# A change to a kernel

A Trainium2 kernel in raw Bass. Each change is traced through the code before it is run; then its result is given, and at the end why.

## The inputs

From the reference program:

~~~python
kernel_name = 'mk_dlrm_tower_d1_rec_r8_09a21f'
~~~

The reference program's inputs, by name, type and shape:

~~~text
dense_ctx: float32 [1024, 16]
ids: int32 [1024, 32]
tbl_0: float32 [1000, 64]
tbl_1: float32 [1000, 64]
tbl_2: float32 [12500, 64]
tbl_3: float32 [1250, 64]
tbl_4: float32 [125000, 64]
tbl_5: float32 [125000, 64]
tbl_6: float32 [1000, 64]
tbl_7: float32 [1250, 64]
tbl_8: float32 [125000, 64]
tbl_9: float32 [1000, 64]
tbl_10: float32 [12500, 64]
tbl_11: float32 [12500, 64]
tbl_12: float32 [1000, 64]
tbl_13: float32 [1250, 64]
tbl_14: float32 [1250, 64]
tbl_15: float32 [1250, 64]
tbl_16: float32 [12500, 64]
tbl_17: float32 [12500, 64]
tbl_18: float32 [1250, 64]
tbl_19: float32 [1000, 64]
tbl_20: float32 [1250, 64]
tbl_21: float32 [12500, 64]
tbl_22: float32 [12500, 64]
tbl_23: float32 [1000, 64]
tbl_24: float32 [1250, 64]
tbl_25: float32 [1250, 64]
tbl_26: float32 [12500, 64]
tbl_27: float32 [1000, 64]
tbl_28: float32 [1000, 64]
tbl_29: float32 [1000, 64]
tbl_30: float32 [1000, 64]
tbl_31: float32 [1000, 64]
W_top1: float32 [512, 512]
b_top1: float32 [512]
W_top2: float32 [512, 256]
b_top2: float32 [256]
W_top3: float32 [256, 1]
L0_rec_W: float32 [496, 64, 64]
~~~

## The kernel

This version passes the check below. Lines that stand in the diff are not repeated here, as marked.

~~~python
from contextlib import ExitStack
import numpy as np
import concourse.bass as bass
# ... lines 4 to 182 stand in the diff
                        a, pairs, odd = first_pair(i), F - 1 - i, i % 2
                        column = w_base(m) + 1 + odd
# ... lines 185 to 395 stand in the diff
                    layer3(n)
def kernel(**inputs):
    import concourse.bacc as _bacc
    from concourse.bass_utils import run_bass_kernel_spmd as _run
    nc = _bacc.Bacc("TRN2", target_bir_lowering=False, num_devices=1)
    arrays = {}
    def given(name, a):
        a = np.ascontiguousarray(a)
        arrays[f"in_{name}_dram"] = a
        return nc.dram_tensor(f"in_{name}_dram", a.shape, mybir.dt.from_np(a.dtype), kind="ExternalInput").ap()
    tables = [given(f"tbl_{f}", inputs[f"tbl_{f}"]) for f in range(F)]
    args = [given(n, inputs[n]) for n in ("L0_rec_W", "W_top1", "b_top1", "W_top2", "b_top2", "W_top3")]
    ctx_and_ids = [given(n, inputs[n]) for n in ("dense_ctx", "ids")]
    index = given("w1_rows", w1_rows())
    out = nc.dram_tensor("out_0_dram", (B, 1), F32, kind="ExternalOutput").ap()
    dlrm_tower(nc, *ctx_and_ids, tables, *args, index, out)
    r = _run(nc, [arrays], core_ids=[0])
    return r.results[0]["out_0_dram"]
~~~

## The check

Each version is built for the chip and then run in the instruction-level simulator with its race detector on. The run must end, and the outputs must be finite and agree with the reference within bounds. A version can fail by a data race, a semaphore race, a deadlock, NaN or inf, wrong values, a read of memory that it has not written, or a refusal by the build. The simulator fills memory that was never written with NaN and refuses most reads of bytes that still belong to an earlier tile.

## Change 1, to the kernel above

~~~diff
--- before.py
+++ after.py
@@ -4,179 +4,221 @@
 from concourse import mybir
 ALU = mybir.AluOpType
 ACT = mybir.ActivationFunctionType
+AX = mybir.AxisListType
 F32 = mybir.dt.float32
 P = 128
 B = 1024
 F = 32
 D = 64
 FP = F // 2
-HB = 512
-HALVES = B // HB
-BT = HB // P
+BANK = 512
+QB = 256
+QUARTERS = B // QB
+QT = QB // P
+TILES = B // P
 NPAIR = F * (F - 1) // 2
 NCTX = 16
-STEPS = FP * HALVES
-UNITS = 2 * NPAIR // 4 + FP // 2
-CHUNK = 64
-CHUNKS = UNITS // CHUNK
+CHUNKS = 4
+SUMS = 64
 H1, H2 = 512, 256
-MLP_BANKS = H1 // P + H2 // P + 1
+MLP_SUMS = H1 // P + H2 // P + 1
 RING = 3
-REDUCE_LAG = 2
+LAG = 2
 TURN = 8
-PRODS = 8
-DIAGS = 2
-GATHERS = 4
-X_SLOTS = 24
-X_AHEAD = 2
-MLP_STEPS = (2, 3, 4)
+COLUMN_PRODS = 7
+ROW_PRODS = 4
+BATCHES = {0: [1, 1, 1, 1, 2, 2, 2, 2, 2, 2]}
+X_AHEAD = {0: 2}
+MLP_STEPS = {"zT": 2, "layer1": 4, "layer2": 5, "layer3": 6}
 def first_pair(i):
     return sum(F - 1 - a for a in range(i))
-def step_of(g):
-    return g // FP, FP - 1 - g % FP
+def pair(i, j):
+    return first_pair(i) + j - i - 1
 def w_base(m):
     return sum(F - 2 * a for a in range(m))
 W_COLUMNS = w_base(FP)
-def groups_of_step(m):
-    return [m] + list(range(FP - 1, m, -1))
-def row_fields():
-    rows = []
-    for g in range(FP):
-        m = step_of(g)[1]
-        for k in groups_of_step(m):
-            if k == m:
-                rows.append((NPAIR + m, first_pair(2 * m)))
-            else:
-                for i in (2 * m, 2 * m + 1):
-                    a = first_pair(i) + 2 * k - i - 1
-                    rows.append((a, a + 1))
-    return rows
-def z_row(u):
-    return 32 * (u % 4) + 2 * (u % CHUNK // 4)
+def row_chunks(m):
+    return [] if m > 11 else [12, 8] if m == 1 else [12, 7] if m == 0 else [12]
+def column_groups(m):
+    return [k for k in range(m + 1, FP) if not any(c <= k < c + 4 for c in row_chunks(m))]
+ROW_UNITS = [(m, c) for m in range(FP - 1, -1, -1) for c in row_chunks(m)]
+def merged(a, b):
+    placed = [((i + 0.5) / len(c), x) for c in (a, b) for i, x in enumerate(c)]
+    return [x for _, x in sorted(placed, key=lambda p: p[0])]
+def make_work():
+    work, begin = [], {}
+    for q in range(QUARTERS):
+        single = None
+        for m in range(FP - 1, -1, -1):
+            begin[q, m] = len(work)
+            ks = column_groups(m)
+            columns = []
+            if len(ks) % 2:
+                if single is None:
+                    single = (m, ks[-1])
+                else:
+                    columns.append(("columns", q, (single, (m, ks[-1]))))
+                    single = None
+                ks = ks[:-1]
+            columns += [("columns", q, ((m, k), (m, k + 1))) for k in reversed(ks[::2])]
+            rows = [("rows", q, QT * q + t, m, c) for c in row_chunks(m) for t in range(QT)]
+            if m % 8 == 0:
+                rows.insert(0, ("own", q, m))
+            if (q, m) == (QUARTERS - 1, 0):
+                work += rows + columns
+                continue
+            work += merged(rows, columns)
+    return work, begin
+def column_slots():
+    return [w[2] for w in make_work()[0] if w[:2] == ("columns", 0)]
+def z_row(v):
+    return 32 * (v % 4) + 2 * (v % SUMS // 4)
 def w1_rows():
     index = np.zeros((P, CHUNKS), np.int32)
-    for u, (a, b) in enumerate(row_fields()):
-        index[z_row(u), u // CHUNK] = a
-        index[z_row(u) + 1, u // CHUNK] = b
+    for a, slot in enumerate(column_slots()):
+        for half, (m, k) in enumerate(slot):
+            for odd in (0, 1):
+                for j in (0, 1):
+                    index[z_row(2 * a + odd) + j, half] = pair(2 * m + odd, 2 * k + j)
+    of = np.zeros(2 * P, np.int32)
+    for n, (m, c) in enumerate(ROW_UNITS):
+        for odd in (0, 1):
+            for j in range(8):
+                of[16 * n + 8 * odd + j] = pair(2 * m + odd, 2 * c + j)
+    for m in range(FP):
+        of[16 * len(ROW_UNITS) + m] = pair(2 * m, 2 * m + 1)
+    of[2 * P - NCTX:] = NPAIR + np.arange(NCTX)
+    index[:, 2:] = of.reshape(2, P).T
     return index
 def make_plan():
-    groups, units = [], []
-    for g in range(STEPS):
-        for k in groups_of_step(step_of(g)[1]):
-            for j in range(1 if k == step_of(g)[1] else 2):
-                units.append((len(groups), j))
-            groups.append((g, k, len(units) - (1 if k == step_of(g)[1] else 2)))
-    first = [next(G for G, x in enumerate(groups) if x[0] == g) for g in range(STEPS)] + [len(groups)]
-    before = [[] for _ in groups]
-    before[0].append(("transpose", 0))
-    for g in range(1, STEPS):
-        before[max(first[g - 1], first[g] - X_AHEAD)].append(("transpose", g))
-    plan, done = [("context", h) for h in range(HALVES)], 0
-    def reduce_up_to(n):
-        nonlocal done
-        while done < n:
-            plan.append(("reduce", done))
-            done += 1
-    for G, (g, k, u) in enumerate(groups):
-        h, m = step_of(g)
-        if k == m and g >= DIAGS:
-            reduce_up_to(groups[first[g - DIAGS]][2] + 1)
-        if k == m and h and g % FP in MLP_STEPS:
-            reduce_up_to(len(units) // HALVES)
-            n = MLP_STEPS.index(g % FP) + 1
-            plan += [("layer1_early", 0)] * (n == 1) + [(f"layer{n}", 0)]
-        plan += before[G]
-        plan.append(("project", G))
-        ready = groups[max(G + 1 - REDUCE_LAG, 0)][2]
-        if ready - done >= TURN:
-            reduce_up_to(done + TURN)
-    plan.append(("layer1_early", HALVES - 1))
-    reduce_up_to(len(units))
-    plan += [(f"layer{n}", HALVES - 1) for n in (1, 2, 3)]
-    return plan, groups, units
+    work, begin = make_work()
+    batches, at = [], {}
+    for q in range(QUARTERS):
+        m = FP
+        for n in BATCHES.get(q, [2] * (FP // 2)):
+            fields = list(range(m - 1, m - 1 - n, -1))
+            m -= n
+            at.setdefault(max(begin[q, fields[0]] - X_AHEAD.get(q, 6), 0), []).append(len(batches))
+            batches.append((q, fields))
+    slots = [w for w, x in enumerate(work) if x[0] == "columns"]
+    plan, sums = [], 0
+    stages = {begin[q, FP - 1 - step]: (what, q - 1) for q in range(1, QUARTERS) for what, step in MLP_STEPS.items()}
+    def sum_up_to(n):
+        nonlocal sums
+        while sums < n:
+            plan.append(("sum", sums))
+            sums += 1
+    for w, x in enumerate(work):
+        plan += [("x", n) for n in at.get(w, [])]
+        if w in stages:
+            plan.append(stages[w])
+        plan.append(("work", w))
+        if w and work[w - 1][0] != "columns":
+            plan.append(("rowsum", w - 1))
+        ready = 2 * sum(s <= w - LAG for s in slots)
+        if ready - sums >= TURN:
+            sum_up_to(sums + TURN)
+    plan += [("zT", QUARTERS - 1), ("early", QUARTERS - 1)]
+    sum_up_to(2 * len(slots))
+    plan += [(f"layer{n}", QUARTERS - 1) for n in (1, 2, 3)]
+    return plan, work, batches
 def dlrm_tower(nc, dense_ctx, ids, tables, W, W1, b1, W2, b2, W3, w1_index, out):
-    plan, groups, units = make_plan()
+    plan, work, batches = make_plan()
     ctx = ExitStack()
     with ctx:
         def sb(name, shape, dt=F32):
             return ctx.enter_context(nc.sbuf_tensor(name, shape, dt))
         def sem(name):
             return ctx.enter_context(nc.semaphore(name))
-        ids_sb = sb("ids_sb", [P, HALVES * BT, F], mybir.dt.int32)
+        ids_sb = sb("ids_sb", [P, TILES, F], mybir.dt.int32)
         w1_index_sb = sb("w1_index_sb", [P, CHUNKS], mybir.dt.int32)
-        context_rows = sb("context_rows", [P, HALVES * BT, NCTX])
-        gathered = sb("gathered", [P, GATHERS, BT, 2, D])
+        rows = sb("rows", [P, 2 * QT, F * D])
         w_sb = sb("w_sb", [P, W_COLUMNS, D])
-        X = sb("X", [P, X_SLOTS, HB])
-        products = sb("products", [P, PRODS, 2, HB])
-        diagonal = sb("diagonal", [P, HALVES, DIAGS, HB])
+        X = sb("X", [P, 2 * FP, QB])
+        column_products = sb("column_products", [P, COLUMN_PRODS, 2, BANK])
+        row_products = sb("row_products", [P, ROW_PRODS, 2, BANK])
         ident = sb("ident", [P, P])
         ones_window = sb("ones_window", [P, 62])
-        diag_window = sb("diag_window", [P, FP, 62])
-        z = sb("z", [P, CHUNKS, HB])
-        h1 = sb("h1", [P, H1 // P, HB])
-        h2 = sb("h2", [P, H2 // P, HB])
+        z_nat = sb("z_nat", [P, 2 * QT, 2 * P])
+        z = sb("z", [P, CHUNKS, QB])
+        h1 = sb("h1", [P, H1 // P, QB])
+        h2 = sb("h2", [P, H2 // P, QB])
+        y = sb("y", [1, QB])
         w1_sb = sb("w1_sb", [P, CHUNKS, H1])
         w2_sb = sb("w2_sb", [P, H1 // P, H2])
         w3_sb = sb("w3_sb", [P, H2 // P])
         b1_sb = sb("b1_sb", [P, H1 // P])
         b2_sb = sb("b2_sb", [P, H2 // P])
-        y = h1[0:1, 0, :]
-        left = ctx.enter_context(nc.psum_tensor("left", [P, RING, 2, HB], F32))
-        xT = ctx.enter_context(nc.psum_tensor("xT", [P, HB], F32))
-        z_sum = ctx.enter_context(nc.psum_tensor("z_sum", [P, HB], F32))
+        left = ctx.enter_context(nc.psum_tensor("left", [P, RING, 2, BANK], F32))
+        turned = ctx.enter_context(nc.psum_tensor("turned", [P, BANK], F32))
+        z_sum = ctx.enter_context(nc.psum_tensor("z_sum", [P, BANK], F32))
         ids_loaded = sem("ids_loaded")
         index_loaded = sem("index_loaded")
-        context_loaded = sem("context_loaded")
+        context_loaded = [sem(f"context_loaded{b}") for b in (0, 1)]
         w1_loaded = sem("w1_loaded")
         mlp_loaded = sem("mlp_loaded")
         w_loaded = [sem(f"w_loaded{m}") for m in range(FP)]
-        rows_gathered = [sem(f"rows_gathered{r}") for r in range(GATHERS)]
-        constants_zeroed = sem("constants_zeroed")
+        rows_gathered = [[sem(f"rows_gathered{b}_{m}") for m in range(FP)] for b in (0, 1)]
+        ident_zeroed = sem("ident_zeroed")
         ident_ready = sem("ident_ready")
-        windows_ready = sem("windows_ready")
-        diagonal_zeroed = sem("diagonal_zeroed")
-        w_zeroed = sem("w_zeroed")
+        window_ready = sem("window_ready")
         transposed = sem("transposed")
-        context_placed = sem("context_placed")
-        x_copied = sem("x_copied")
+        copied = sem("copied")
         projected = sem("projected")
         multiplied = sem("multiplied")
-        reduced = sem("reduced")
+        dve_summed = sem("dve_summed")
+        act_summed = sem("act_summed")
+        summed = sem("summed")
         z_copied = sem("z_copied")
         layer_summed = sem("layer_summed")
         layer_copied = sem("layer_copied")
         y_stored = sem("y_stored")
         slot, freed, use, mlp_banks = {}, [], 0, 0
+        begun = set()
+        turn = {}
         for what, n in plan:
-            if what == "project":
+            if what == "work":
                 slot[what, n] = use
                 freed.append((multiplied, n + 1))
                 use += 1
-            elif what in ("layer1_early", "layer2", "layer3"):
-                for piece in range(2 if what == "layer1_early" else 1):
-                    slot[what.removesuffix("_early"), n, piece] = use
-                    mlp_banks += 1 if what == "layer3" else 2
+            elif what in ("x", "zT"):
+                turn[what, n] = len(turn)
+            elif what in ("early", "layer1", "layer2", "layer3") and ("layer1" if what == "early" else what, n) not in begun:
+                name = "layer1" if what == "early" else what
+                begun.add((name, n))
+                for piece in range(2 if name == "layer1" else 1):
+                    slot[name, n, piece] = use
+                    mlp_banks += 1 if name == "layer3" else 2
                     freed.append((layer_copied, mlp_banks))
                     use += 1
         def claim(eng, n):
             if n >= RING:
                 eng.wait_ge(*freed[n - RING])
             return n % RING
-        diag_group = [next(G for G, x in enumerate(groups) if x[0] == g) for g in range(STEPS)]
-        final_group = {}
-        for G, (g, k, u) in enumerate(groups):
-            final_group[step_of(g)[0], k] = G
-        def units_through(G):
-            return groups[G + 1][2] if G + 1 < len(groups) else len(units)
-        def x_slot(h, k):
-            return (FP * h + FP - 1 - k) % X_SLOTS
+        batch_of = {(q, m): n for n, (q, fields) in enumerate(batches) for m in fields}
+        columns_before, rows_before = [], []
+        for x in work:
+            n = len(columns_before)
+            columns_before.append(sum(a[0] == "columns" for a in work[:n]))
+            rows_before.append(sum(a[0] != "columns" for a in work[:n]))
+        work_of_quarter = [sum(x[1] <= q for x in work) for q in range(QUARTERS)]
+        ROWS_IN_QUARTER = len(ROW_UNITS) * QT + 2
+        def on_dve(n):
+            return n % 2 == 0
+        def wait_row_sums(eng, n):
+            if (n + 1) // 2:
+                eng.wait_ge(dve_summed, (n + 1) // 2)
+            if n // 2:
+                eng.wait_ge(act_summed, n // 2)
+        def z_nat_free(eng, q):
+            if q >= 2:
+                eng.wait_ge(transposed, turn["zT", q - 2] + 1)
+        def least_field(x):
+            return min(m for m, k in x[2]) if x[0] == "columns" else x[3] if x[0] == "rows" else x[2]
         block = ctx.enter_context(nc.Block())
         @block.sync
         def _(sp):
             sp.dma_start(ids_sb[:, :, :], ids.rearrange("(t p) f -> p t f", p=P)).then_inc(ids_loaded, 16)
-            sp.dma_start(context_rows[:, :, :], dense_ctx.rearrange("(t p) f -> p t f", p=P)).then_inc(context_loaded, 16)
-            sp.dma_start(w1_index_sb[:, :], w1_index).then_inc(index_loaded, 16)
             for m in range(FP - 1, -1, -1):
                 for i in (2 * m, 2 * m + 1):
                     if i < F - 1:
@@ -185,211 +227,288 @@
                         sp.dma_start(w_sb[D * odd:D * odd + D, column:column + pairs, :],
                                      W[a:a + pairs].rearrange("p d e -> d p e")).then_inc(w_loaded[m], 16)
                 if m == FP // 2:
-                    sp.dma_start(w2_sb[:, :, :], W2.rearrange("(c p) n -> p c n", p=P)).then_inc(mlp_loaded, 16)
-                    with nc.allow_non_contiguous_dma(reason="a few hundred words"):
-                        sp.dma_start(w3_sb[:, :], W3.rearrange("(c p) n -> p (c n)", p=P)).then_inc(mlp_loaded, 16)
-                        sp.dma_start(b1_sb[:, :], b1.rearrange("(c p) -> p c", p=P)).then_inc(mlp_loaded, 16)
-                        sp.dma_start(b2_sb[:, :], b2.rearrange("(c p) -> p c", p=P)).then_inc(mlp_loaded, 16)
-            for h in range(HALVES):
-                sp.wait_ge(layer_copied, MLP_BANKS * (h + 1))
-                sp.dma_start(out[h * HB:(h + 1) * HB, :].rearrange("b o -> o b"), y).then_inc(y_stored, 16)
-            sp.wait_ge(y_stored, 16 * HALVES)
+                    sp.dma_start(w1_index_sb[:, :], w1_index).then_inc(index_loaded, 16)
+            context = dense_ctx.rearrange("(q t p) f -> q p t f", p=P, t=QT)
+            for q in (0, 1):
+                sp.dma_start(z_nat[:, QT * q:QT * (q + 1), 2 * P - NCTX:], context[q]).then_inc(context_loaded[q], 16)
+            sp.dma_start(w2_sb[:, :, :], W2.rearrange("(c p) n -> p c n", p=P)).then_inc(mlp_loaded, 16)
+            with nc.allow_non_contiguous_dma(reason="a few hundred words"):
+                sp.dma_start(w3_sb[:, :], W3.rearrange("(c p) n -> p (c n)", p=P)).then_inc(mlp_loaded, 16)
+                sp.dma_start(b1_sb[:, :], b1.rearrange("(c p) -> p c", p=P)).then_inc(mlp_loaded, 16)
+                sp.dma_start(b2_sb[:, :], b2.rearrange("(c p) -> p c", p=P)).then_inc(mlp_loaded, 16)
+            for q in range(QUARTERS):
+                sp.wait_ge(layer_copied, MLP_SUMS * (q + 1))
+                sp.dma_start(out[q * QB:(q + 1) * QB, :].rearrange("b o -> o b"), y[:, :]).then_inc(y_stored, 16)
+                if q + 2 < QUARTERS:
+                    sp.dma_start(z_nat[:, q % 2 * QT:(q % 2 + 1) * QT, 2 * P - NCTX:],
+                                 context[q + 2]).then_inc(context_loaded[q % 2], 16)
+            sp.wait_ge(y_stored, 16 * QUARTERS)
         @block.gpsimd
         def _(pool):
-            nc.gpsimd.memset(ident[:, :], 0.0).then_inc(constants_zeroed, 1)
-            pool.wait_ge(constants_zeroed, 1)
+            nc.gpsimd.memset(ident[:, :], 0.0).then_inc(ident_zeroed, 1)
+            pool.wait_ge(ident_zeroed, 1)
             nc.gpsimd.affine_select(out=ident[:, :], in_=ident[:, :], compare_op=ALU.not_equal, fill=1.0, base=0,
                                     pattern=[[-1, P]], channel_multiplier=1).then_inc(ident_ready, 1)
             pool.wait_ge(ids_loaded, 16)
-            def gather(g, odd, t):
-                h, m = step_of(g)
-                f = 2 * m + odd
-                if g >= GATHERS and (odd, t) == (0, 0):
-                    pool.wait_ge(transposed, HALVES + g - GATHERS + 1)
-                pool.indirect_dma_start(
-                    out=gathered[:, g % GATHERS, t, odd, :], out_offset=None, in_=tables[f],
-                    in_offset=bass.IndirectOffsetOnAxis(ap=ids_sb[:, h * BT + t, f:f + 1], axis=0),
-                ).then_inc(rows_gathered[g % GATHERS], 16)
-            for g in range(STEPS):
-                if g == FP:
+            for q in range(QUARTERS):
+                if q >= 2:
+                    pool.wait_ge(multiplied, work_of_quarter[q - 2])
+                if q == 1:
                     pool.wait_ge(index_loaded, 16)
                     for c in range(CHUNKS):
                         pool.indirect_dma_start(
                             out=w1_sb[:, c, :], out_offset=None, in_=W1,
                             in_offset=bass.IndirectOffsetOnAxis(ap=w1_index_sb[:, c:c + 1], axis=0),
                         ).then_inc(w1_loaded, 16)
-                for odd in (0, 1):
-                    for t in range(BT):
-                        gather(g, odd, t)
+                for m in range(FP - 1, -1, -1):
+                    for t in range(QT):
+                        for f in (2 * m, 2 * m + 1):
+                            pool.indirect_dma_start(
+                                out=rows[:, q % 2 * QT + t, f * D:(f + 1) * D], out_offset=None, in_=tables[f],
+                                in_offset=bass.IndirectOffsetOnAxis(ap=ids_sb[:, QT * q + t, f:f + 1], axis=0),
+                            ).then_inc(rows_gathered[q % 2][m], 16)
         @block.vector
         def _(dve):
-            nc.vector.memset(ones_window[:, :], 0.0).then_inc(windows_ready, 1)
-            nc.vector.memset(diag_window[:, :, :], 0.0).then_inc(windows_ready, 1)
-            nc.vector.memset(diagonal[:, :, :, :], 0.0).then_inc(diagonal_zeroed, 1)
-            for m in range(FP):
-                nc.vector.memset(w_sb[0:D, w_base(m), :], 0.0).then_inc(w_zeroed, 1)
-            dve.wait_ge(windows_ready, 2)
-            nc.vector.memset(ones_window[0:D, 30:31], 1.0).then_inc(windows_ready, 1)
-            nc.vector.memset(ones_window[D:P, 31:32], 1.0).then_inc(windows_ready, 1)
-            nc.vector.memset(diag_window[D:P, :, 31:32], 1.0).then_inc(windows_ready, 1)
-            dve.wait_ge(ident_ready, 1)
-            nc.vector.tensor_copy(diag_window[0:NCTX, :, 30], ident[0:NCTX, 0:FP]).then_inc(windows_ready, 1)
-            def multiply(G):
-                g, k, u = groups[G]
-                h, m = step_of(g)
-                s = slot["project", G] % RING
-                dve.wait_ge(x_copied, g + 1)
-                dve.wait_ge(projected, G + 1)
-                if k == m:
-                    if g % FP < DIAGS:
-                        dve.wait_ge(context_placed, DIAGS * (h + 1))
+            nc.vector.memset(ones_window[:, :], 0.0).then_inc(window_ready, 1)
+            dve.wait_ge(window_ready, 1)
+            nc.vector.memset(ones_window[0:D, 30:31], 1.0).then_inc(window_ready, 1)
+            nc.vector.memset(ones_window[D:P, 31:32], 1.0).then_inc(window_ready, 1)
+            def multiply(w):
+                dve.wait_ge(projected, w + 1)
+                x, s = work[w], slot["work", w] % RING
+                q = x[1]
+                if x[0] == "columns":
+                    a = columns_before[w]
+                    if a >= COLUMN_PRODS:
+                        dve.wait_ge(summed, 2 * (a - COLUMN_PRODS + 1))
+                    (m, k), (m2, k2) = x[2]
+                    n = q % 2 * FP + k
+                    if k == k2:
+                        nc.vector.tensor_tensor(
+                            column_products[:, a % COLUMN_PRODS, :, :].rearrange("p o (g b) -> p (o g) b", b=QB),
+                            left[:, s, :, :].rearrange("p o (g b) -> p (o g) b", b=QB),
+                            X[:, n:n + 1, :].to_broadcast([P, 4, QB]), ALU.mult).then_inc(multiplied, 1)
                     else:
-                        dve.wait_ge(reduced, units_through(diag_group[g - DIAGS]))
-                    nc.vector.tensor_tensor(diagonal[D:P, h, g % DIAGS, :], left[D:P, s, 0, :], X[D:P, x_slot(h, k), :],
-                                            ALU.mult).then_inc(multiplied, 1)
+                        nc.vector.tensor_tensor(
+                            column_products[:, a % COLUMN_PRODS, :, :], left[:, s, :, :],
+                            X[:, n:n + 2, :].rearrange("p g b -> p (g b)").unsqueeze(1).to_broadcast([P, 2, BANK]),
+                            ALU.mult).then_inc(multiplied, 1)
                     return
-                if G >= PRODS:
-                    dve.wait_ge(reduced, units_through(G - PRODS))
-                nc.vector.tensor_tensor(products[:, G % PRODS, :, :], left[:, s, :, :],
-                                        X[:, x_slot(h, k):x_slot(h, k) + 1, :].to_broadcast([P, 2, HB]),
-                                        ALU.mult).then_inc(multiplied, 1)
+                n = rows_before[w]
+                if n >= ROW_PRODS:
+                    wait_row_sums(dve, n - ROW_PRODS + 1)
+                if x[0] == "rows":
+                    t, c = x[2] % (2 * QT), x[4]
+                    nc.vector.tensor_tensor(
+                        row_products[:, n % ROW_PRODS, :, :], left[:, s, :, :],
+                        rows[:, t:t + 1, 2 * D * c:2 * D * (c + 4)].to_broadcast([P, 2, BANK]),
+                        ALU.mult).then_inc(multiplied, 1)
+                else:
+                    m, b = x[2], q % 2 * QT
+                    own = rows[:, b:b + QT, 2 * D * m:2 * D * (m + 8)].rearrange("p t (m o d) -> p t m o d", o=2, d=D)
+                    nc.vector.tensor_tensor(
+                        row_products[:, n % ROW_PRODS, :, :].rearrange("p t (m d) -> p t m d", d=D),
+                        left[:, s, :, :].rearrange("p t (m d) -> p t m d", d=D),
+                        own[:, :, :, 1, :], ALU.mult).then_inc(multiplied, 1)
+            def row_sum(w):
+                x, n = work[w], rows_before[w]
+                if not on_dve(n):
+                    return
+                dve.wait_ge(multiplied, w + 1)
+                z_nat_free(dve, x[1])
+                if x[0] == "rows":
+                    column = 16 * ROW_UNITS.index(x[3:5])
+                    nc.vector.tensor_reduce(z_nat[:, x[2] % (2 * QT), column:column + 16],
+                                            row_products[:, n % ROW_PRODS, :, :].rearrange("p o (j d) -> p (o j) d", d=D),
+                                            AX.X, ALU.add).then_inc(dve_summed, 1)
+                else:
+                    column, t = 16 * len(ROW_UNITS) + x[2], x[1] % 2 * QT
+                    nc.vector.tensor_reduce(z_nat[:, t:t + QT, column:column + 8],
+                                            row_products[:, n % ROW_PRODS, :, :].rearrange("p t (m d) -> p t m d", d=D),
+                                            AX.X, ALU.add).then_inc(dve_summed, 1)
             for what, n in plan:
-                if what == "project":
+                if what == "work":
                     multiply(n)
+                elif what == "rowsum":
+                    row_sum(n)
         @block.scalar
         def _(act):
-            def place_context(h):
-                act.wait_ge(transposed, h + 1)
-                act.wait_ge(diagonal_zeroed, 1)
-                for d in range(DIAGS):
-                    nc.scalar.activation(diagonal[0:NCTX, h, d, :], xT[0:NCTX, :], ACT.Copy).then_inc(context_placed, 1)
-            def copy_x(g):
-                h, m = step_of(g)
-                act.wait_ge(transposed, HALVES + g + 1)
-                if g >= X_SLOTS:
-                    act.wait_ge(multiplied, final_group[step_of(g - X_SLOTS)] + 1)
-                nc.scalar.activation(X[:, x_slot(h, m), :], xT[:, :], ACT.Copy).then_inc(x_copied, 1)
-            def copy_z(c):
-                act.wait_ge(reduced, CHUNK * (c + 1))
-                if c >= CHUNKS:
-                    act.wait_ge(layer_summed, MLP_BANKS * (c // CHUNKS - 1) + H1 // P)
-                nc.scalar.activation(z[:, c % CHUNKS, :], z_sum[:, :], ACT.Copy).then_inc(z_copied, 1)
-            def relu(what, h, piece):
-                s = slot[what, h, piece] % RING
-                n = MLP_BANKS * h + {"layer1": 0, "layer2": H1 // P}[what] + 2 * piece
+            def copy_x(n):
+                q, fields = batches[n]
+                act.wait_ge(transposed, turn["x", n] + 1)
+                if q >= 2:
+                    act.wait_ge(multiplied, work_of_quarter[q - 2])
+                a, b = q % 2 * FP + fields[-1], q % 2 * FP + fields[0] + 1
+                nc.scalar.activation(X[:, a:b, :], turned[:, 0:QB * (b - a)].rearrange("p (k b) -> p k b", b=QB),
+                                     ACT.Copy).then_inc(copied, 1)
+            def row_sum(w):
+                x, n = work[w], rows_before[w]
+                if on_dve(n):
+                    return
+                act.wait_ge(multiplied, w + 1)
+                z_nat_free(act, x[1])
+                for o in (0, 1):
+                    for j in range(8):
+                        if x[0] == "rows":
+                            tile, column = x[2] % (2 * QT), 16 * ROW_UNITS.index(x[3:5]) + 8 * o + j
+                        else:
+                            tile, column = x[1] % 2 * QT + o, 16 * len(ROW_UNITS) + x[2] + j
+                        product = row_products[:, n % ROW_PRODS, o, j * D:(j + 1) * D]
+                        ins = nc.scalar.activation(product, product, ACT.Copy,
+                                                   accum_out=z_nat[:, tile, column:column + 1])
+                ins.then_inc(act_summed, 1)
+            def z_free(q):
+                if q:
+                    act.wait_ge(layer_summed, MLP_SUMS * (q - 1) + H1 // P)
+            def copy_z_sum(q):
+                act.wait_ge(summed, SUMS * (q + 1))
+                z_free(q)
+                nc.scalar.activation(z[:, 0:2, :], z_sum[:, :].rearrange("p (c b) -> p c b", b=QB),
+                                     ACT.Copy).then_inc(z_copied, 1)
+            def copy_zT(q):
+                act.wait_ge(transposed, turn["zT", q] + 1)
+                z_free(q)
+                nc.scalar.activation(z[:, 2:4, :], turned[:, :].rearrange("p (c b) -> p c b", b=QB),
+                                     ACT.Copy).then_inc(copied, 1)
+            def relu(what, q, piece):
+                s = slot[what, q, piece] % RING
+                n = MLP_SUMS * q + {"layer1": 0, "layer2": H1 // P}[what] + 2 * piece
                 act.wait_ge(mlp_loaded, 64)
-                if what == "layer1" and h:
-                    act.wait_ge(y_stored, 16 * h)
                 for j in (0, 1):
                     c = 2 * piece + j
                     to, bias = (h1, b1_sb) if what == "layer1" else (h2, b2_sb)
                     act.wait_ge(layer_summed, n + j + 1)
-                    nc.scalar.activation(to[:, c, :], left[:, s, j, :], ACT.Relu,
+                    nc.scalar.activation(to[:, c, :], left[:, s, j, 0:QB], ACT.Relu,
                                          bias=bias[:, c:c + 1]).then_inc(layer_copied, 1)
             for what, n in plan:
-                if what == "context":
-                    place_context(n)
-                elif what == "transpose":
+                if what == "x":
                     copy_x(n)
-                elif what == "reduce" and n % CHUNK == CHUNK - 1:
-                    copy_z(n // CHUNK)
+                elif what == "rowsum":
+                    row_sum(n)
+                elif what == "sum" and n % SUMS == SUMS - 1:
+                    copy_z_sum(n // SUMS)
+                elif what == "zT":
+                    copy_zT(n)
                 elif what in ("layer1", "layer2"):
                     for piece in range(2 if what == "layer1" else 1):
                         relu(what, n, piece)
                 elif what == "layer3":
-                    act.wait_ge(layer_summed, MLP_BANKS * (n + 1))
-                    nc.scalar.activation(y, left[0:1, slot[what, n, 0] % RING, 0, :],
+                    act.wait_ge(layer_summed, MLP_SUMS * (n + 1))
+                    if n:
+                        act.wait_ge(y_stored, 16 * n)
+                    nc.scalar.activation(y[:, :], left[0:1, slot["layer3", n, 0] % RING, 0, 0:QB],
                                          ACT.Copy).then_inc(layer_copied, 1)
         @block.tensor
         def _(pe):
-            def transpose_context(h):
-                if h == 0:
+            def turned_free(n):
+                if n:
+                    pe.wait_ge(copied, n)
+            def transpose_x(n):
+                q, fields = batches[n]
+                if n == 0:
                     pe.wait_ge(ident_ready, 1)
-                    pe.wait_ge(context_loaded, 16)
+                for m in fields:
+                    pe.wait_ge(rows_gathered[q % 2][m], 16 * 2 * QT * (q // 2 + 1))
+                turned_free(turn["x", n])
+                for m in fields:
+                    for t in range(QT):
+                        column = QB * (m - fields[-1]) + P * t
+                        ins = nc.tensor.transpose(turned[:, column:column + P],
+                                                  rows[:, q % 2 * QT + t, 2 * D * m:2 * D * (m + 1)], ident[:, :])
+                ins.then_inc(transposed, 1)
+            def transpose_z(q):
+                pe.wait_ge(context_loaded[q % 2], 16 * (q // 2 + 1))
+                wait_row_sums(pe, ROWS_IN_QUARTER * (q + 1))
+                turned_free(turn["zT", q])
+                for c in (0, 1):
+                    for t in range(QT):
+                        column = QB * c + P * t
+                        ins = nc.tensor.transpose(turned[:, column:column + P], z_nat[:, q % 2 * QT + t, P * c:P * c + P], ident[:, :])
+                ins.then_inc(transposed, 1)
+            def weights(odd, m, k, n):
+                column = w_base(m) + 2 * (k - m)
+                return w_sb[D * odd:D * odd + D, column:column + n, :].rearrange("p a e -> p (a e)")
+            def project(w):
+                x = work[w]
+                q, s = x[1], claim(pe, slot["work", w])
+                pe.wait_ge(copied, turn["x", batch_of[q, least_field(x)]] + 1)
+                if q == 0:
+                    for m in [m for m, k in x[2]] if x[0] == "columns" else [x[3]] if x[0] == "rows" else range(x[2], x[2] + 8):
+                        pe.wait_ge(w_loaded[m], 32 if m < FP - 1 else 16)
+                if x[0] == "columns":
+                    for g, (m, k) in enumerate(x[2]):
+                        for odd in (0, 1):
+                            ins = nc.tensor.matmul(left[:, s, odd, QB * g:QB * (g + 1)], weights(odd, m, k, 2),
+                                                   X[D * odd:D * odd + D, q % 2 * FP + m, :], start=True, stop=True)
+                elif x[0] == "rows":
+                    t, m, c = x[2] % QT, x[3], x[4]
+                    for odd in (0, 1):
+                        ins = nc.tensor.matmul(left[:, s, odd, :], X[D * odd:D * odd + D, q % 2 * FP + m, P * t:P * (t + 1)],
+                                               weights(odd, m, c, 8), start=True, stop=True)
                 else:
-                    pe.wait_ge(context_placed, DIAGS * h)
-                for t in range(BT):
-                    ins = nc.tensor.transpose(xT[0:NCTX, t * P:(t + 1) * P], context_rows[:, h * BT + t, :], ident[:, :])
-                ins.then_inc(transposed, 1)
-            def transpose_x(g):
-                pe.wait_ge(rows_gathered[g % GATHERS], 16 * 2 * BT * (g // GATHERS + 1))
-                if g == 0:
-                    pe.wait_ge(context_placed, DIAGS * HALVES)
-                else:
-                    pe.wait_ge(x_copied, g)
-                for t in range(BT):
-                    ins = nc.tensor.transpose(xT[:, t * P:(t + 1) * P],
-                                              gathered[:, g % GATHERS, t, :, :].rearrange("p a d -> p (a d)"), ident[:, :])
-                ins.then_inc(transposed, 1)
-            def project(G):
-                g, k, u = groups[G]
-                h, m = step_of(g)
-                if k == m:
-                    pe.wait_ge(x_copied, g + 1)
-                    if h == 0:
-                        pe.wait_ge(w_loaded[m], 32 if m < FP - 1 else 16)
-                    if g == 0:
-                        pe.wait_ge(w_zeroed, FP)
-                s = claim(pe, slot["project", G])
-                for odd in ([0] if k == m else [0, 1]):
-                    part, column = slice(D * odd, D * odd + D), w_base(m) + 2 * (k - m)
-                    ins = nc.tensor.matmul(left[:, s, odd, :], w_sb[part, column:column + 2, :].rearrange("p a e -> p (a e)"),
-                                           X[part, x_slot(h, m), :], start=True, stop=True)
+                    for t in range(QT):
+                        for j in range(8):
+                            m = x[2] + j
+                            ins = nc.tensor.matmul(left[:, s, t, D * j:D * (j + 1)], X[0:D, q % 2 * FP + m, P * t:P * (t + 1)],
+                                                   w_sb[0:D, w_base(m) + 1, :], start=True, stop=True)
                 ins.then_inc(projected, 1)
             def reduce(v):
-                G, j = units[v]
-                g, k, u = groups[G]
-                h, m = step_of(g)
+                w = column_work[v // 2]
                 if v == 0:
-                    pe.wait_ge(windows_ready, 6)
-                pe.wait_ge(multiplied, G + 1)
-                if v % CHUNK == 0 and v:
-                    pe.wait_ge(z_copied, v // CHUNK)
-                q, t = v % 4, v % CHUNK // 4
-                window = diag_window[:, m, :] if k == m else ones_window[:, :]
-                nc.tensor.matmul(z_sum[32 * q:32 * q + 32, :], window[:, 30 - 2 * t:62 - 2 * t],
-                                 diagonal[:, h, g % DIAGS, :] if k == m else products[:, G % PRODS, j, :],
-                                 start=(t == 0), stop=(t == CHUNK // 4 - 1)).then_inc(reduced, 1)
-            def layer1(h, early):
+                    pe.wait_ge(window_ready, 3)
+                pe.wait_ge(multiplied, w + 1)
+                if v % SUMS == 0 and v:
+                    pe.wait_ge(z_copied, v // SUMS)
+                r, t = v % 4, v % SUMS // 4
+                nc.tensor.matmul(z_sum[32 * r:32 * r + 32, :], ones_window[:, 30 - 2 * t:62 - 2 * t],
+                                 column_products[:, v // 2 % COLUMN_PRODS, v % 2, :],
+                                 start=(t == 0), stop=(t == SUMS // 4 - 1)).then_inc(summed, 1)
+            def layer1(q, chunks, begins, ends):
                 pe.wait_ge(w1_loaded, 16 * CHUNKS)
-                pe.wait_ge(z_copied, CHUNKS * (h + 1) - early)
+                if 2 in chunks:
+                    pe.wait_ge(copied, turn["zT", q] + 1)
+                if 0 in chunks:
+                    pe.wait_ge(z_copied, q + 1)
                 for piece in (0, 1):
-                    s = claim(pe, slot["layer1", h, piece]) if early else slot["layer1", h, piece] % RING
+                    s = claim(pe, slot["layer1", q, piece]) if begins else slot["layer1", q, piece] % RING
                     for j in (0, 1):
                         n = 2 * piece + j
-                        for c in range(CHUNKS - 1) if early else [CHUNKS - 1]:
-                            ins = nc.tensor.matmul(left[:, s, j, :], w1_sb[:, c, n * P:(n + 1) * P], z[:, c, :],
-                                                   start=(c == 0), stop=(c == CHUNKS - 1))
-                        if not early:
+                        for c in chunks:
+                            ins = nc.tensor.matmul(left[:, s, j, 0:QB], w1_sb[:, c, n * P:(n + 1) * P], z[:, c, :],
+                                                   start=(begins and c == chunks[0]), stop=(ends and c == chunks[-1]))
+                        if ends:
                             ins.then_inc(layer_summed, 1)
-            def layer2(h):
+            def layer2(q):
                 pe.wait_ge(mlp_loaded, 64)
-                s = claim(pe, slot["layer2", h, 0])
+                s = claim(pe, slot["layer2", q, 0])
                 for n in range(H2 // P):
                     for c in range(H1 // P):
                         if n == 0:
-                            pe.wait_ge(layer_copied, MLP_BANKS * h + c + 1)
-                        ins = nc.tensor.matmul(left[:, s, n, :], w2_sb[:, c, n * P:(n + 1) * P], h1[:, c, :],
+                            pe.wait_ge(layer_copied, MLP_SUMS * q + c + 1)
+                        ins = nc.tensor.matmul(left[:, s, n, 0:QB], w2_sb[:, c, n * P:(n + 1) * P], h1[:, c, :],
                                                start=(c == 0), stop=(c == H1 // P - 1))
                     ins.then_inc(layer_summed, 1)
-            def layer3(h):
-                s = claim(pe, slot["layer3", h, 0])
+            def layer3(q):
+                s = claim(pe, slot["layer3", q, 0])
                 for c in range(H2 // P):
-                    pe.wait_ge(layer_copied, MLP_BANKS * h + H1 // P + c + 1)
-                    ins = nc.tensor.matmul(left[0:1, s, 0, :], w3_sb[:, c:c + 1], h2[:, c, :],
+                    pe.wait_ge(layer_copied, MLP_SUMS * q + H1 // P + c + 1)
+                    ins = nc.tensor.matmul(left[0:1, s, 0, 0:QB], w3_sb[:, c:c + 1], h2[:, c, :],
                                            start=(c == 0), stop=(c == H2 // P - 1))
                 ins.then_inc(layer_summed, 1)
+            column_work = [w for w, x in enumerate(work) if x[0] == "columns"]
             for what, n in plan:
-                if what == "context":
-                    transpose_context(n)
-                elif what == "transpose":
+                if what == "x":
                     transpose_x(n)
-                elif what == "project":
+                elif what == "work":
                     project(n)
-                elif what == "reduce":
+                elif what == "sum":
                     reduce(n)
-                elif what in ("layer1_early", "layer1"):
-                    layer1(n, what == "layer1_early")
+                elif what == "zT":
+                    transpose_z(n)
+                elif what == "early":
+                    layer1(n, [2, 3], True, False)
+                elif what == "layer1":
+                    layer1(n, [0, 1] if n == QUARTERS - 1 else [2, 3, 0, 1], n < QUARTERS - 1, True)
                 elif what == "layer2":
                     layer2(n)
                 elif what == "layer3":
~~~

### Trace

1. Hunks in order.
   - Constants and planning: four quarters of 256 rows. Work items are "columns", "rows" and "own". `make_work`, `w1_rows` and `make_plan` are rewritten.
   - Buffers: `rows`, `X` [P,32,256], `column_products` (7), `row_products` (4), `z_nat`, `z`, `y`. PSUM holds `left` (6 banks), `turned` and `z_sum`.
   - Semaphores: `copied`, `dve_summed`, `act_summed`, `summed`, and per-field `rows_gathered[b][m]`.
   - sync: context goes straight into `z_nat`, and the MLP loads move later.
   - gpsimd: all table gathers go into `rows`; the W1 gathers come at q == 1.
   - vector: four multiply forms and the even row sums.
   - scalar: `copy_x`, odd row sums through `accum_out`, `copy_z_sum`, `copy_zT`.
   - tensor: `transpose_x`, `transpose_z`, three projection forms, `reduce`, and the MLP on 256 columns.

2. Space per partition. `W_COLUMNS` = 512 - 240 = 272, so `w_sb` = 69632. The sum is 1024 + 16 + 32768 (`rows`) + 69632 + 32768 (`X`) + 28672 + 16384 + 512 + 248 + 4096 (`z_nat`) + 4096 (`z`) + 4096 (`h1`) + 2048 (`h2`) + 1024 (`y`) + 8192 + 4096 + 8 + 16 + 8 = 209704 bytes. The Trainium skill, on SBUF, gives about 208 KiB usable, so about 3,100 are left. PSUM: 12 KiB + 2 + 2 = 16 KiB, exactly full. Both fit.

3. Work counts per quarter. Column groups for m = 15..0 number 0,1,2,3,0,1,2,3,4,5,6,7,8,9,6,7, which sum to 64. That is 32 slots and 64 sums, agreeing with `SUMS = 64`. The odd ones are m = 14, 12, 10, 8, 6, 4, 2, 0, paired as (14,12) with k = 15 and three pairs with k = 11, so `k == k2` holds for each single pair. Row units: 12 + 2 = 14, times 2 tiles, plus 2 own = 30, agreeing with `ROWS_IN_QUARTER`. A quarter has 62 items. Pairs: 256 + 224 + 16 = 496 = `NPAIR`. The index table closes.

4. Are the operands legal? A columns matmul has weights [64,128] and moving [64,256], into half a bank. The order is g0/odd0, g0/odd1, g1/odd0, g1/odd1, and each bank only sees one row tile, since odd selects the bank. Each matmul starts and stops alone, so the second `start=True` in a bank destroys no open sum. A rows matmul outputs [128,512], one bank. Columns `2*(12-m)+8` end at 32-2m, the end of m's block. `own` uses `w_base(m)+1` on partitions 0..63, which the load with odd = 0 writes. Column 0, no longer zeroed, is no longer read. Each multiply has one PSUM input and at most three free dimensions.

5. Are X and `rows` ready? `project` waits `copied` for the batch of the least field. Fields come in descending order, so the larger k are already copied. DVE waits `projected`, which follows that copy and the `rows_gathered` waits before the transpose. The gathers of q ≥ 2 wait `multiplied` at 62*(q-1), the last reader of quarter q-2. A semaphore in `rows_gathered` gets 4 DMAs per use, and 64 or 128 is waited. These close.

6. Now the order of `zT` against the last row sum. The plan appends `("work", w)` and then, `if w and work[w - 1][0] != "columns"`, `("rowsum", w - 1)`. A row sum thus follows the next work item. Stages are put before their work item: `if w in stages: plan.append(stages[w])`. Where does `("zT", 0)` fall? `"zT": 2` gives `begin[1, 13]`.

7. Value of `begin[1, 13]`. In quarter 1, m = 15 has no columns and no rows. m = 14 has ks = [15], stored in `single`, and appends nothing. So `begin[1,15] = begin[1,14] = begin[1,13]` = 62, the first item of the quarter. The two steps give no distance at all.

8. What is item 61? For (q, m) = (0, 0) the special branch does not apply, since it is for `(QUARTERS - 1, 0)`. Rows are own, (12,t0), (12,t1), (7,t0), (7,t1): five. Columns are the single pair and three doubles: four. `merged` places rows at .1, .3, .5, .7, .9 and columns at .125, .375, .625, .875. The last is .9, a rows item. So item 61 is `("rows", 0, 1, 0, 7)`, with `rows_before[61]` = 29.

9. The plan around w = 62 is then: `("work", 61)`, the row sum of item 60 only if that is not columns (.875 is columns, so none), any x batches, `("zT", 0)`, `("work", 62)`, `("rowsum", 61)`. Could another place issue row sum 61 earlier? The only append of "rowsum" is the one quoted, so no.

10. The engines at that point. n = 29 is odd, `on_dve(29)` is False, and row sum 61 belongs to ScalarE. Before `zT`, ScalarE has done odd n = 1..27, which is 14 increments of `act_summed`.
    - PE in `transpose_z(0)`: `wait_row_sums(pe, ROWS_IN_QUARTER * (q + 1))` with 30 gives `dve_summed` ≥ 15 and `act_summed` ≥ 15. The first can be met (n = 0..28 even). The second needs n = 29.
    - ScalarE in `copy_zT(0)`: `act.wait_ge(transposed, turn["zT", q] + 1)`. Only PE's `transpose_z(0)` brings `transposed` there, and `row_sum(61)` stands behind this wait in the same queue.
    PE waits for ScalarE's 15th sum, and ScalarE waits for PE's transpose. No other engine increments either semaphore. The cycle holds on every schedule.

11. Does the stage dictionary perhaps overwrite the key 62? layer1 is at `begin[1,11]` = 65, layer2 at `begin[1,10]` = 67 and layer3 at `begin[1,9]` = 69, so `zT` stays at 62. At m = 0 of the last quarter rows precede columns, so that final `zT` would have been sound; quarters 0 to 2 are not protected by it.

12. Remaining places. `row_products` reuse waits both sum counters for n-3 items, `column_products` waits `summed` for slot a-7, and `turned` is guarded by `copied`. In `z_nat`, context bytes 240..255 are disjoint from the sums. `y` waits `y_stored`. Nothing here fails in quarter 0 before the stop.

13. Weighing: shapes, space and index tables hold, and quarter 0 is ordered by its waits. The certain fault is the circular wait at the first `zT`, met at item 62. The forecast is a deadlock between the tensor and scalar queues.

Verdict before the run: it deadlocks (chance of passing: 3 in 100).

### Result

The version deadlocked.

~~~text
DeadlockException: Deadlock detected!
simulate(): machine quiescent with 17 timeline(s) still parked — deadlock:
  Core 0: PE waits for ACT, ACT waits for PE.
  Core 0: PE is stuck at I-3768 (EventSemaphore, just before kernel.py:426): act_summed (Sem162) is 14 and must be >= 15. ACT I-2181 (Activation, kernel.py:357) would add 1, but comes 16 instructions after I-2164, where ACT is stuck; 45 more instructions would add to it.
  Core 0: ACT is stuck at I-2164 (Activation, kernel.py:371): transposed (Sem157) is 13 and must be >= 14. PE I-3772 (Matmult, kernel.py:426) would add 1, but comes 4 instructions after I-3768, where PE is stuck; 24 more instructions would add to it.
  Core 0: PL is stuck at I-702 (RegisterMove, just before kernel.py:266): multiplied (Sem160) is 62 and must be >= 124. DVE I-1131 (TensorTensor, kernel.p
~~~

## Trying a fix

Step 10 of the trace found this cycle. PE's act_summed wait (14, needs 15) is `wait_row_sums` in `transpose_z(0)`; ACT's transposed wait (13, needs 14) is `copy_zT(0)`, queued before `row_sum(61)`. The stage must follow that row sum. The PL line is cut.

~~~diff
--- before.py
+++ after.py
@@ -111,9 +111,9 @@
     for w, x in enumerate(work):
         plan += [("x", n) for n in at.get(w, [])]
-        if w in stages:
-            plan.append(stages[w])
         plan.append(("work", w))
         if w and work[w - 1][0] != "columns":
             plan.append(("rowsum", w - 1))
+        if w in stages:
+            plan.append(stages[w])
         ready = 2 * sum(s <= w - LAG for s in slots)
         if ready - sums >= TURN:
~~~

At items 62, 124 and 186 the last row sum of the quarter now precedes `zT`, so ScalarE reaches its 15th sum of each quarter without waiting for the transpose. The MLP stages move one item too, and `slot` and `freed` follow the same plan. Their waits name only earlier entries. The risk is a hidden fault in the later quarters, such as a race or wrong values through `accum_out`, which the deadlock kept from view. Chance of passing: 83 in 100.

The patched version passed the check.

The run confirms that placing the stages after the row sum ends the cycle, and that no later race, deadlock or wrong value shows; the patched version was not run on a chip. The patch cures the fault. It gives up the item of distance by which `zT` preceded new work, and delays all three MLP stages by one item without need. Issuing the pending row sum just before `zT`, and not again after the work item, would by the code also break this cycle (not run).

## Why change 1 failed

The deciding rule is in the code: ScalarE's stream places the needed increment behind a wait on the tensor queue, whose own stream places the reverse. The Trainium skill gives each engine its own instruction stream, so a chip would hang too (not run). Before the change ScalarE made no row sums. The tensor queue reduced every unit itself, and `reduce_up_to(len(units) // HALVES)` stood before each MLP stage of the first half.

The trace in hindsight. The forecast was right. Steps 7 to 10 decided it, and the patched version, which only moves the stages behind the work item and the row sum, passes. Pool's wait for 124 agrees with the 62 items a quarter of step 3. One word of step 12 is false: `2 * P - NCTX:` selects fp32 elements 240..255 of a `z_nat` row, not bytes, though they are disjoint from the sums in columns 0..239. No step rested on left-out lines. The first result did not reach the output; the pass of the patched version supports the index tables, the space total and the waits of the later quarters.

To carry over. When a plan delays one kind of item by a step and inserts a stage at a computed index, work out that index where leading groups are empty. Then check, for every increment the stage waits for, that it does not stand in its own engine's queue behind a wait that only this stage can satisfy, directly or through another engine.
